# A change to a kernel

A Trainium2 kernel in Tile for eight cores. Each change is traced through the code before it is run; then its result is given, and at the end why.

## The inputs

From the reference program:

~~~python
kernel_name = 'mk_adaln_d1_jaxref_r4_683526'
~~~

The reference program's inputs, by name, type and shape, before any split over the cores:

~~~text
L0_attn_hidden_states: bfloat16 [8, 512, 256]
L0_attn_Wq: bfloat16 [256, 256]
L0_attn_Wk_down: bfloat16 [64, 256]
L0_attn_Wv_down: bfloat16 [64, 256]
L0_attn_q_to_latent: bfloat16 [16, 16, 64]
L0_attn_v_up: bfloat16 [16, 64, 16]
L0_attn_Wout: bfloat16 [256, 256]
L0_ffn_gate_w: bfloat16 [16, 256]
L0_ffn_up_w: bfloat16 [16, 1024, 256]
L0_ffn_up_b: bfloat16 [16, 1024]
L0_ffn_gw: bfloat16 [16, 1024, 256]
L0_ffn_gb: bfloat16 [16, 1024]
L0_ffn_down_w: bfloat16 [16, 256, 1024]
L0_ffn_down_b: bfloat16 [16, 256]
L0_ffn_sh_gate_w: bfloat16 [512, 256]
L0_ffn_sh_up_w: bfloat16 [512, 256]
L0_ffn_sh_down_w: bfloat16 [256, 512]
L0_c: bfloat16 [8, 256]
L0_wmod: bfloat16 [256, 1536]
~~~

## The kernel

This version passes the check below.

~~~python
import numpy as np
from concourse import mybir
import concourse.bass as bass
from concourse.libnrt import CoreAddress, get_dma_mask_from_physical, logical_to_physical_core_id
AF = mybir.ActivationFunctionType
ALU = mybir.AluOpType
AX = mybir.AxisListType
BF = mybir.dt.bfloat16
F16 = mybir.dt.float16
F32 = mybir.dt.float32
I32 = mybir.dt.int32
G8 = [list(range(8))]
NP = 4
LIMIT = 55.0
GRID = [-90.0, -17.0, -8.0, -4.0, -2.0, -1.0, 0.0, 0.25, 0.5, 0.75, 1.0, 1.25, 1.5, 2.0, 4.0, 8.0, 17.5]
def input_shard_spec():
    c = ("core_a", "core_b", "hbm")
    return {
        "L0_attn_hidden_states": (c, None, None),
        "L0_c": (c, None),
        "L0_ffn_up_w": (c, None, None),
        "L0_ffn_up_b": (c, None),
        "L0_ffn_gw": (c, None, None),
        "L0_ffn_gb": (c, None),
        "L0_ffn_down_w": (c, None, None),
        "L0_ffn_down_b": (c, None),
    }
def _pack(cols, dt):
    off, parts, o = {}, [], 0
    for n, a in cols.items():
        off[n] = (o, a.shape[1])
        o += a.shape[1]
        parts.append(a)
    return np.ascontiguousarray(np.concatenate(parts, 1)).astype(dt), off
def _consts():
    p = np.arange(128)
    c, e, k = p // 32, (p // 16) % 2, p % 16
    e2, b2 = p // 64, p % 64
    early = {
    }
    early["hms"] = 0.125 * ((p // 16)[:, None] == np.arange(8)[None])
    early["hm"] = ((p // 16)[:, None] == np.arange(32)[None]).astype(float)
    h = {}
    h["comb"] = ((e[:, None] == e[None]) & (k[:, None] == k[None])).astype(float)
    h["combh"] = -0.5 * h["comb"]
    h["esum"] = ((e[:, None] == e[None]) & (c[:, None] == 0)).astype(float)
    h["tri"] = ((e2[:, None] == e2[None]) & (b2[:, None] < b2[None])).astype(float)
    h["blk1"] = (e2[:, None] == e2[None]).astype(float)
    h["iota"] = np.tile(np.arange(512.0)[None], (128, 1))
    h["sid"] = np.repeat((p[:, None] + 128 * np.arange(4)[None]), 64, axis=1).astype(float)
    s4 = np.zeros((128, 32))
    for r in range(4):
        s4[r] = (np.arange(32) // 16) == (r % 2)
    h["sel4"] = s4
    h["blkb"] = (64.0 * b2)[:, None]
    f = {}
    f["pick"] = ((c[:, None] == 0) & (k[:, None] == 0) & (e[:, None] == e2[None])).astype(float)
    hh = np.arange(16)
    f["selq"] = (p[:, None] == 32 * (hh // 8) + hh % 8).astype(float)
    f["selk"] = (p[:, None] == 64 + 32 * (hh // 8) + hh % 8).astype(float)
    g = np.array(GRID)
    w = g[1:] - g[:-1]
    dlo = np.concatenate([[g[0]], g[1:16] - g[:15]])
    dst = np.concatenate([[w[0]], w[1:] - w[:-1]])
    f["tab"] = np.stack([dlo[k], dst[k]], 1)
    f["thr0"] = g[k][:, None]
    f["kv"] = (k / 16.0)[:, None]
    f["stepv"] = np.tile(np.array([1.0 / 16**n for n in range(1, NP)])[None], (128, 1))
    return _pack(early, np.float32), _pack(h, np.float16), _pack(f, np.float32)
def kernel(tc, ins, outs):
    nc = tc.nc
    V, S, P, T = nc.vector, nc.scalar, nc.gpsimd, nc.tensor
    I = {k.replace("L0_attn_", "").replace("L0_ffn_", "").replace("L0_", ""): v for k, v in ins.items()}
    out = outs[0]
    (etab, eoff), (htab, hoff), (ftab, foff) = _consts()
    edram = nc.inline_tensor(etab)
    hdr = nc.inline_tensor(htab)
    fdr = nc.inline_tensor(ftab)
    pid = nc.gpsimd.partition_id()
    with (
        tc.sbuf_pool(name="w", bufs=1) as W,
        tc.sbuf_pool(name="wk", bufs=2) as K2,
        tc.sbuf_pool(name="ex", bufs=4) as EX,
        tc.sbuf_pool(name="sl", bufs=1) as K1,
        tc.sbuf_pool(name="gx", bufs=8) as GX,
        tc.psum_pool(name="big", bufs=2) as PB,
        tc.psum_pool(name="sm", bufs=2) as PA,
        tc.psum_pool(name="cx", bufs=2) as PC,
        tc.tile_pool(name="dr", bufs=1, space=bass.MemoryType.DRAM) as DR,
    ):
        def big(dt=F32):
            return PB.tile([128, 2, 512], F32, name="big")
        def tp():
            return PA.tile([128, 1024], BF, name="tp", tag="sm")
        def acc(shape, name="acc"):
            return PA.tile(shape, F32, name=name, tag="sm")
        npair = [0]
        def pair():
            npair[0] += 1
            if npair[0] % 3:
                b = big()
                return b[:, 0, :], b[:, 1, :]
            a0 = PC.tile([128, 512], F32, name="cxa", tag="cx")
            a1 = PC.tile([128, 512], F32, name="cxb", tag="cx")
            return a0[:], a1[:]
        cT = W.tile([128, 2], BF, name="cT")
        mhalf = W.tile([128, 4], F32, name="mhalf")
        V.memset(mhalf[:], -0.5)
        S.activation(W.tile([1, 1], F32, name="warm")[:], mhalf[0:1, 0:1], AF.Exp)
        x = W.tile([128, 4, 256], BF, name="x")
        wmA = W.tile([128, 2, 512], BF, name="wmA")
        wmB = W.tile([128, 2, 1024], BF, name="wmB")
        wqT = W.tile([128, 2, 256], BF, name="wqT")
        wkn = W.tile([64, 256], BF, name="wkn")
        wvn = W.tile([64, 256], BF, name="wvn")
        ql = W.tile([128, 2, 64], BF, name="ql")
        vu = W.tile([64, 16, 16], BF, name="vu")
        woT = W.tile([128, 2, 256], BF, name="woT")
        won = W.tile([128, 2, 256], BF, name="won")
        xT = W.tile([128, 2, 512], BF, name="xT")
        gwb = W.tile([128, 2, 16], BF, name="gwb")
        gw2n = W.tile([2, 256], BF, name="gw2n")
        biT = W.tile([128, 2, 16], BF, name="biT")
        ctE = W.tile([128, etab.shape[1]], F32, name="ctE")
        ctH = W.tile([128, htab.shape[1]], F16, name="ctH")
        ctF = W.tile([128, ftab.shape[1]], F32, name="ctF")
        hs = I["hidden_states"][0].rearrange("(a p) d -> p a d", p=128)
        wmd = I["wmod"].rearrange("(k p) j -> p k j", p=128)
        nc.sync.dma_start(out=x[:], in_=hs)
        with nc.allow_non_contiguous_dma(reason="256 elements"):
            nc.scalar.dma_start(out=cT[:], in_=I["c"].rearrange("o (k p) -> p (o k)", p=128))
        nc.scalar.dma_start(out=wmA[:], in_=wmd[:, :, 0:512])
        nc.sync.dma_start(out=ql[:], in_=I["q_to_latent"].rearrange("h d l -> (h d) l").rearrange("(k p) l -> p k l", p=128))
        nc.sync.dma_start(out=wkn[:], in_=I["Wk_down"][:, :])
        nc.sync.dma_start_transpose(wqT[:], I["Wq"][:, :])
        nc.gpsimd.dma_start(out=vu[:], in_=I["v_up"].rearrange("h l d -> l h d"))
        nc.sync.dma_start(out=ctE[:], in_=edram[:])
        nc.sync.dma_start(out=wvn[:], in_=I["Wv_down"][:, :])
        nc.sync.dma_start(out=wmB[:], in_=wmd[:, :, 512:1536])
        nc.sync.dma_start_transpose(woT[:], I["Wout"][:, :])
        nc.sync.dma_start_transpose(gwb[:], I["gate_w"][:, :])
        nc.sync.dma_start(out=won[:], in_=I["Wout"].rearrange("(k p) h -> p k h", p=128))
        nc.sync.dma_start_transpose(xT[:], I["hidden_states"][0])
        def cf(n):
            if n in eoff:
                o, wd = eoff[n]
                return ctE[:, o:o + wd]
            o, wd = foff[n]
            return ctF[:, o:o + wd]
        def ch(n):
            o, wd = hoff[n]
            return ctH[:, o:o + wd]
        upT = [W.tile([128, 2, 1024], BF, name=f"upT{e}") for e in range(2)]
        gnT = [W.tile([128, 2, 1024], BF, name=f"gnT{e}") for e in range(2)]
        dnT = [W.tile([128, 8, 256], BF, name=f"dnT{e}") for e in range(2)]
        sgT = W.tile([128, 2, 512], BF, name="sgT")
        suT = W.tile([128, 2, 512], BF, name="suT")
        sdT = W.tile([128, 4, 256], BF, name="sdT")
        nc.sync.dma_start(out=ctF[:], in_=fdr[:])
        nc.sync.dma_start(out=ctH[:], in_=hdr[:])
        nc.sync.dma_start_transpose(sgT[:], I["sh_gate_w"][:, :])
        nc.sync.dma_start_transpose(suT[:], I["sh_up_w"][:, :])
        nc.sync.dma_start_transpose(sdT[:], I["sh_down_w"][:, :])
        nc.sync.dma_start_transpose(biT[:, 0:1, :], I["up_b"].rearrange("e (f p) -> (e f) p", p=128))
        nc.sync.dma_start_transpose(biT[:, 1:2, :], I["gb"].rearrange("e (f p) -> (e f) p", p=128))
        for e in range(2):
            nc.sync.dma_start_transpose(gnT[e][:], I["gw"][e])
            nc.sync.dma_start_transpose(upT[e][:], I["up_w"][e])
            nc.sync.dma_start_transpose(dnT[e][:], I["down_w"][e])
        dbr = W.tile([1, 512], BF, name="dbr")
        nc.sync.dma_start(out=dbr[:], in_=I["down_b"].rearrange("(o e) d -> o (e d)", o=1))
        dd = DR.tile([4096, 256], BF, name="dd")
        idb = W.tile([128, 128], BF, name="idb")
        idf = W.tile([128, 128], F32, name="idf")
        P.memset(idb[:], 0.0)
        P.affine_select(out=idb[:], in_=idb[:], pattern=[[-1, 128]], compare_op=ALU.not_equal, fill=1.0, base=0, channel_multiplier=1)
        P.tensor_copy(idf[:], idb[:])
        onef = W.tile([128, 128], F32, name="onef")
        P.memset(onef[:], 1.0)
        ones = W.tile([1, 128], BF, name="ones")
        V.memset(ones[:], 1.0)
        cf32 = W.tile([128, 2], F32, name="cf32")
        V.tensor_copy(cf32[:], cT[:])
        ce = W.tile([128, 2], F32, name="ce")
        S.activation(ce[:], cf32[:], AF.Exp, scale=-1.0)
        V.tensor_scalar(ce[:], ce[:], 1.0, None, op0=ALU.add)
        V.reciprocal(ce[:], ce[:])
        scf = W.tile([128, 2], F32, name="scf")
        V.tensor_tensor(scf[:], cf32[:], ce[:], op=ALU.mult)
        scT = W.tile([128, 2, 2], BF, name="scT")
        V.tensor_copy(scT[:, :, 0], scf[:])
        V.tensor_tensor(scT[:, :, 1], scf[:], scT[:, :, 0], op=ALU.subtract)
        mod = W.tile([128, 12], F32, name="mod")
        modp = W.tile([128, 12], F32, name="modp")
        def modcols(lo, n, src):
            pm = acc([128, 12, 2])
            for j in range(n):
                for k in range(2):
                    T.matmul(pm[:, j, :], lhsT=src[:, k, j * 128:(j + 1) * 128], rhs=scT[:, k, :], start=(k == 0), stop=(k == 1))
            V.reduce_sum(mod[:, lo:lo + n], pm[:, 0:n, :], axis=AX.X)
            V.tensor_scalar(modp[:, lo:lo + n], mod[:, lo:lo + n], 1.0, None, op0=ALU.add)
        modcols(0, 4, wmA)
        def guard4(dst, src, half):
            V.tensor_scalar(half, src, 0.0, 0.5, op0=ALU.is_ge, op1=ALU.subtract)
            V.tensor_tensor(dst, src, half, op=ALU.mult)
            V.scalar_tensor_tensor(dst, dst, 0.125, half, op0=ALU.max, op1=ALU.mult)
        gaG = W.tile([128, 256], F32, name="gaG")
        sbB = W.tile([128, 256], F32, name="sbB")
        cbB = W.tile([128, 256], F32, name="cbB")
        gbG = W.tile([128, 256], F32, name="gbG")
        scB = W.tile([128, 2, 2, 128], BF, name="scB")
        def row(lo, dst):
            pb_ = acc([128, 256])
            for i in range(4):
                T.matmul(pb_[:], lhsT=scB[:, i // 2, i % 2, :], rhs=wmB[:, i // 2, lo:lo + 256], start=(i == 0), stop=(i == 3))
            if dst is cbB:
                S.activation(dst[:], pb_[:], AF.Copy, bias=1.0)
            elif dst is sbB:
                S.copy(dst[:], pb_[:])
            else:
                gbt = K2.tile([128, 256], F32, name="gbt")
                guard4(dst[:], pb_[:], gbt[:])
        def late_cols():
            modcols(4, 6, wmB[:, :, 0:768])
            V.tensor_copy(scB[:], scT[:].unsqueeze(3).to_broadcast([128, 2, 2, 128]))
        def late_ga():
            row(0, gaG)
            V.scalar_tensor_tensor(wog[:], woT[:], 4.0, gaG[:].unsqueeze(1).to_broadcast([128, 2, 256]), op0=ALU.mult, op1=ALU.mult)
        def late_b():
            row(256, sbB)
            row(512, cbB)
        def late_gb():
            row(768, gbG)
        def late_sdg():
            V.scalar_tensor_tensor(sdg[:], sdT[:], 4.0, gbG[:].unsqueeze(1).to_broadcast([128, 4, 256]), op0=ALU.mult, op1=ALU.mult)
        def transposed(dst, blocks, eng=None):
            t_ = tp()
            o = 0
            for b in blocks:
                rows, w_ = b.shape[0], b.shape[1]
                T.transpose(t_[0:w_, o:o + rows], b, idb[0:rows, 0:rows])
                o += rows
            n = blocks[0].shape[1]
            src = t_[0:n, 0:o]
            if eng is S:
                S.copy(dst, src)
            else:
                V.tensor_copy(dst, src)
        qlT = W.tile([64, 256], BF, name="qlT")
        wkf = W.tile([128, 2, 256], BF, name="wkf")
        wvf = W.tile([128, 2, 256], BF, name="wvf")
        transposed(qlT[:], [ql[:, k, :] for k in range(2)], S)
        for wn, rhs, dst in ((wkn, qlT[:], wkf), (wvn, vu[:].rearrange("p h d -> p (h d)"), wvf)):
            pf = big()[:, 0, :].rearrange("p (k n) -> p k n", k=2)
            for k in range(2):
                T.matmul(pf[:, k, :], lhsT=wn[:, k * 128:(k + 1) * 128], rhs=rhs, start=True, stop=True)
            S.copy(dst[:], pf)
        def ln_stats(src, n, mv):
            for a in range(n):
                st = K2.tile([128, 6], F32, name="st")
                V.bn_stats(st[:], src(a))
                V.bn_aggr(mv[:, a, :], st[:])
            rs = K2.tile([128, 4], F32, name="rs")
            V.tensor_scalar(rs[:, 0:n], mv[:, 0:n, 1], 1e-5, None, op0=ALU.add)
            P.tensor_tensor(rs[:, 0:n], rs[:, 0:n], mhalf[:, 0:n], op=ALU.pow)
            return rs
        mv1 = W.tile([128, 4, 2], F32, name="mv1")
        rs1 = ln_stats(lambda a: x[:, a, :], 4, mv1)
        xn = W.tile([128, 4, 256], BF, name="xn")
        for a in range(4):
            V.tensor_scalar(xn[:, a, :], x[:, a, :], mv1[:, a, 0:1], rs1[:, a:a + 1], op0=ALU.subtract, op1=ALU.mult)
        hT = W.tile([128, 2, 512], BF, name="hT")
        tph = tp()
        for k in range(2):
            for a in range(4):
                T.transpose(tph[:, k * 512 + a * 128:k * 512 + (a + 1) * 128], xn[:, a, k * 128:(k + 1) * 128], idb[:])
        V.tensor_scalar(hT[:, 0, :], tph[:, 0:512], modp[:, 2:3], mod[:, 0:1], op0=ALU.mult, op1=ALU.add)
        S.activation(hT[:, 1, :], tph[:, 512:1024], AF.Identity, scale=modp[:, 3:4], bias=mod[:, 1:2])
        QT = W.tile([128, 2, 512], BF, name="QT")
        KT = W.tile([128, 2, 512], BF, name="KT")
        def proj(wt, oc, ps_):
            for k in range(2):
                T.matmul(ps_[:], lhsT=wt[:, k, oc * 128:(oc + 1) * 128], rhs=hT[:, k, :], start=(k == 0), stop=(k == 1))
            return ps_[:]
        def cxt():
            return PC.tile([128, 512], F32, name="cxp", tag="cx")
        S.copy(QT[:, 0, :], proj(wqT, 0, cxt()))
        S.copy(KT[:, 0, :], proj(wkf, 0, cxt()))
        Qm = W.tile([128, 2, 8, 512], BF, name="Qm", tag="qa")
        lastmask, lastmm = [], []
        def mask_q(oc, h):
            lastmask[:] = [V.tensor_scalar(Qm[:, oc, h, :], QT[:, oc, :], cf("hms")[:, h:h + 1], None, op0=ALU.mult).ins]
        mask_q(0, 0)
        mask_q(0, 1)
        mask_q(0, 2)
        mask_q(0, 3)
        Va = W.tile([128, 4, 16, 17], BF, name="Va")
        vam = P.memset(Va[:, :, :, 16:17], 1.0)
        with tc.issue_after(vam.ins):
            zt = W.tile([128, 512], BF, name="zt")
            P.memset(zt[:], 0.0)
            for i in range(4):
                nc.sync.dma_start(out=dd[i * 1024:(i + 1) * 1024, :].rearrange("(p b a) d -> p b (a d)", p=128, b=4), in_=zt[:].unsqueeze(1).to_broadcast([128, 4, 512]))
            nc.gpsimd.dma_start(out=gw2n[:], in_=I["gate_w"][bass.ds(pid * 2, 2), :])
        wog = W.tile([128, 2, 256], BF, name="wog")
        sdg = W.tile([128, 4, 256], BF, name="sdg")
        gw2T = W.tile([128, 2, 2], BF, name="gw2T")
        bif = W.tile([128, 2, 16], F32, name="bif")
        gwm = W.tile([128, 2, 16], F32, name="gwm")
        gws = W.tile([128, 2, 16], F32, name="gws")
        GH = W.tile([128, 2, 16], F32, name="GH")
        gwc = W.tile([128, 2, 16], F32, name="gwc")
        gwx = W.tile([128, 2, 2, 16], BF, name="gwx")
        gac = W.tile([128, 2], F32, name="gac")
        gah = W.tile([128, 2], F32, name="gah")
        gg = W.tile([128, 2, 16], F32, name="gg")
        ggx = W.tile([128, 2, 2, 16], BF, name="ggx")
        w2x = W.tile([128, 2, 2, 16], BF, name="w2x")
        def late_small():
            for k in range(2):
                V.tensor_scalar(gwm[:, k, :], gwb[:, k, :], modp[:, 8 + k:9 + k], None, op0=ALU.mult)
                V.tensor_scalar(gws[:, k, :], gwb[:, k, :], mod[:, 6 + k:7 + k], None, op0=ALU.mult)
            pgh = acc([128, 2, 16])
            for i, g_ in enumerate((gwm, gws)):
                for k in range(2):
                    T.matmul(pgh[:, i, :], lhsT=onef[:], rhs=g_[:, k, :], start=(k == 0), stop=(k == 1))
            V.tensor_copy(GH[:], pgh[:])
            V.scalar_tensor_tensor(gwc[:], GH[:, 0, :].unsqueeze(1).to_broadcast([128, 2, 16]), -1.0 / 256, gwm[:], op0=ALU.mult, op1=ALU.add)
            V.tensor_copy(gwx[:, 0], gwc[:])
            V.tensor_tensor(gwx[:, 1], gwc[:], gwx[:, 0], op=ALU.subtract)
        def late_w2():
            guard4(gac[:], mod[:, 4:6], gah[:])
            for k in range(2):
                V.tensor_scalar(gg[:, k, :], gwc[:, k, :], gac[:, k:k + 1], 4.0, op0=ALU.mult, op1=ALU.mult)
            V.tensor_copy(ggx[:, 0], gg[:])
            V.tensor_tensor(ggx[:, 1], gg[:], ggx[:, 0], op=ALU.subtract)
            pw = acc([128, 2, 16])
            for oc in range(2):
                for i in range(4):
                    T.matmul(pw[:, oc, :], lhsT=won[:, i // 2, oc * 128:(oc + 1) * 128], rhs=ggx[:, i % 2, i // 2, :], start=(i == 0), stop=(i == 3))
            V.tensor_copy(w2x[:, 0], pw[:])
            V.tensor_tensor(w2x[:, 1], pw[:], w2x[:, 0], op=ALU.subtract)
        def late_bias():
            V.tensor_copy(bif[:], biT[:])
            transposed(gw2T[:].rearrange("p a b -> p (a b)"), [gw2n[:, k * 128:(k + 1) * 128] for k in range(2)])
        flag = W.tile([1, 1], I32, name="flag")
        E_ = mybir.EngineType
        slow = []
        def logit_bound():
            hm = W.tile([128, 32], BF, name="hm")
            V.tensor_copy(hm[:], cf("hm"))
            pn = acc([128, 512])
            for i in range(4):
                sq = K2.tile([128, 512], BF, name="sq")
                src = (QT, KT)[i // 2][:, i % 2, :]
                V.tensor_tensor(sq[:], src, src, op=ALU.mult)
                T.matmul(pn[32 * i:32 * i + 32, :], lhsT=hm[:], rhs=sq[:], start=True, stop=True, tile_position=(0, 32 * i))
            nrm = W.tile([128, 1], F32, name="nrm")
            V.reduce_max(nrm[:], pn[:], axis=AX.X)
            pnn = acc([16, 2])
            T.matmul(pnn[:, 0:1], lhsT=cf("selq"), rhs=nrm[:], start=True, stop=True)
            T.matmul(pnn[:, 1:2], lhsT=cf("selk"), rhs=nrm[:], start=True, stop=True)
            nq = W.tile([16, 2], F32, name="nq")
            V.tensor_copy(nq[:], pnn[:])
            over = W.tile([16, 1], F32, name="over")
            V.tensor_tensor(over[:], nq[:, 0:1], nq[:, 1:2], op=ALU.mult)
            V.tensor_scalar(over[:], over[:], 64.0 * LIMIT * LIMIT, None, op0=ALU.is_gt)
            pf_ = acc([1, 1])
            T.matmul(pf_[:], lhsT=onef[0:16, 0:1], rhs=over[:], start=True, stop=True)
            with nc.allow_low_precision(reason="a count of at most 16"):
                V.reduce_sum(flag[:], pf_[:], axis=AX.X)
        def behind(fn):
            def go():
                with tc.issue_after(lastmm[0]), tc.issue_after(lastmask[0]):
                    fn()
            return go
        def v_proj():
            for i in range(4):
                if i % 2 == 0:
                    pv = cxt()
                for k in range(2):
                    T.matmul(pv[:, (i % 2) * 256:(i % 2 + 1) * 256], lhsT=hT[:, k, i * 128:(i + 1) * 128], rhs=wvf[:, k, :], start=(k == 0), stop=(k == 1))
                if i % 2:
                    V.tensor_copy(Va[:, i - 1:i + 1, :, 0:16], pv[:].rearrange("p (i h d) -> p i h d", i=2, h=16))
            for h in range(4, 8):
                mask_q(0, h)
        def second_half():
            V.tensor_copy(QT[:, 1, :], proj(wqT, 1, acc([128, 512])))
            S.copy(KT[:, 1, :], proj(wkf, 1, acc([128, 512])))
            for h in range(8):
                mask_q(1, h)
        fill = [behind(v_proj), behind(second_half), behind(late_cols), behind(late_ga), behind(late_b), behind(late_small), behind(late_w2), behind(late_gb), behind(logit_bound), behind(late_bias)]
        x2 = W.tile([128, 4, 256], F32, name="x2")
        h2T = W.tile([128, 2, 512], BF, name="h2T")
        h2n = W.tile([128, 4, 256], BF, name="h2n")
        zz = W.tile([16, 2, 512], BF, name="zz")
        cls_pool, lastexp = [], []
        NOSYNC = mybir.DependencyInfo(mybir.DependencyClass.NoSync, mybir.DependencyReason.DATA)
        units = []
        for j in (3, 0, 1, 2):
            nh = min(8 // (j + 1), 8)
            us = [(oc, h0, nh) for oc in range(2) for h0 in range(0, 8, nh)]
            units += [(j, u, n == len(us) - 1) for n, u in enumerate(us)]
        def logits(j, u):
            oc, h0, nh = u
            pb = big()[:].rearrange("p b n -> p (b n)")
            for i in range(j + 1):
                step = min(nh, 4)
                for h in range(0, nh, step):
                    o = (i * nh + h) * 128
                    lastmm[:] = [T.matmul(pb[:, o:o + step * 128], lhsT=KT[:, oc, i * 128:(i + 1) * 128],
                             rhs=Qm[:, oc, h0 + h:h0 + h + step, j * 128:(j + 1) * 128], start=True, stop=True).ins]
            wd = nh * (j + 1) * 128
            eT = EX.tile([128, 1024], BF, name="eT")
            lastexp[:] = [S.activation(eT[:, 0:wd], pb[:, 0:wd], AF.Exp).ins]
            dg = eT[:, j * nh * 128:wd].rearrange("p (h t) -> p h t", h=nh)
            af = P.affine_select(out=dg, in_=dg, pattern=[[0, nh], [1, 128]], compare_op=ALU.is_ge,
                                 fill=0.0, base=0, channel_multiplier=-1)
            cls_pool[:] = [af.ins]
            return eT
        def ctx(bank):
            return bank[:, 0:272].rearrange("p (h d) -> p h d", h=16)
        def context(j, u, eT, pc):
            oc, h0, nh = u
            for hh in range(nh):
                h = 8 * oc + h0 + hh
                for i in range(j + 1):
                    o = (i * nh + hh) * 128
                    T.matmul(pc[:, h, :], lhsT=eT[:, o:o + 128], rhs=Va[:, i, h, :], start=(i == 0), stop=(i == j))
        def post(j, bank):
            pc = ctx(bank)
            ts = slice(j * 128, (j + 1) * 128)
            rec = K2.tile([128, 16], F32, name="rec")
            V.reciprocal(rec[:], pc[:, :, 16])
            hd = K2.tile([128, 16, 16], BF, name="hd")
            V.tensor_tensor(hd[:], pc[:, :, 0:16], rec[:].unsqueeze(2).to_broadcast([128, 16, 16]), op=ALU.mult)
            hdT = K2.tile([128, 2, 128], BF, name="hdT")
            hv = hd[:].rearrange("p h d -> p (h d)")
            transposed(hdT[:].rearrange("p a b -> p (a b)"), [hv[:, oc * 128:(oc + 1) * 128] for oc in range(2)])
            pa = big()[:, 0, :] if j == 2 else acc([128, 512], "pa")
            po, pz, pzt = pa[:, 0:256], pa[:, 256:272], pa[0:16, 272:400]
            for oc in range(2):
                T.matmul(po, lhsT=hdT[:, oc, :], rhs=wog[:, oc, :], start=(oc == 0), stop=(oc == 1))
            for i in range(4):
                T.matmul(pz, lhsT=xT[:, i // 2, ts], rhs=gwx[:, i % 2, i // 2, :], start=(i == 0), stop=False)
            for i in range(4):
                T.matmul(pz, lhsT=hdT[:, i // 2, :], rhs=w2x[:, i % 2, i // 2, :], start=False, stop=(i == 3))
            V.tensor_tensor(x2[:, j, :], po, x[:, j, :], op=ALU.add)
            mvj = K2.tile([128, 1, 2], F32, name="mvj")
            rs2 = ln_stats(lambda a: x2[:, j, :], 1, mvj)
            tm = K2.tile([128, 256], F32, name="tm")
            V.scalar_tensor_tensor(tm[:], x2[:, j, :], mvj[:, 0, 0:1], cbB[:], op0=ALU.subtract, op1=ALU.mult)
            zt_ = K2.tile([128, 16], F32, name="ztok")
            V.scalar_tensor_tensor(zt_[:], pz, rs2[:, 0:1], GH[:, 1, :], op0=ALU.mult, op1=ALU.add)
            V.tensor_scalar(zt_[:], zt_[:], 17.0, -90.0, op0=ALU.min, op1=ALU.max)
            T.transpose(pzt, zt_[:], idf[:])
            V.scalar_tensor_tensor(h2n[:, j, :], tm[:], rs2[:, 0:1], sbB[:], op0=ALU.mult, op1=ALU.add)
            V.tensor_copy(zz[:, 0, ts], pzt)
            V.tensor_tensor(zz[:, 1, ts], pzt, zz[:, 0, ts], op=ALU.subtract)
        AHEAD = 2
        pend, pcs, donej = [], {}, []
        def drain_one():
            j, u, last, eT = pend.pop(0)
            if j not in pcs:
                pcs[j] = PC.tile([128, 512], F32, name="pcx", tag="cx")
            context(j, u, eT, ctx(pcs[j]))
            if last:
                donej.append(j)
        for n, (j, u, last) in enumerate(units):
            if n == 16:
                with tc.high_priority():
                    slow.append(nc.values_load(flag[0:1, 0:1], engines=(E_.Pool, E_.Activation, E_.PE, E_.DVE), min_val=0, max_val=16))
            eT = logits(j, u)
            pend.append((j, u, last, eT))
            if len(pend) > AHEAD:
                drain_one()
            if fill:
                f_ = fill.pop(0)
                if f_:
                    f_()
            if donej:
                jj = donej.pop(0)
                post(jj, pcs[jj])
        while pend:
            drain_one()
        while fill:
            fill.pop(0)()
        while donej:
            jj = donej.pop(0)
            post(jj, pcs[jj])
        sil = S.activation(W.tile([1, 1], F32, name="warm2")[:], mhalf[0:1, 0:1], AF.Silu)
        tc.add_manual_dep(sil.ins, lastexp[0].name, NOSYNC, reason="Silu table behind the last exponential")
        act = W.tile([128, 4, 512], BF, name="act_s")
        def shared_T(j):
            t_ = tp()
            for k in range(2):
                T.transpose(t_[:, k * 128:(k + 1) * 128], h2n[:, j, k * 128:(k + 1) * 128], idb[:])
            S.copy(h2T[:, :, j * 128:(j + 1) * 128], t_[:, 0:256].rearrange("p (k t) -> p k t", k=2))
        def shared_f(hf, f, eng):
            cs = slice(hf * 256, hf * 256 + 256)
            pg_, pu_ = pair()
            for k in range(2):
                T.matmul(pg_[:, 0:256], lhsT=sgT[:, k, f * 128:(f + 1) * 128], rhs=h2T[:, k, cs], start=(k == 0), stop=(k == 1))
            for k in range(2):
                T.matmul(pu_[:, 0:256], lhsT=suT[:, k, f * 128:(f + 1) * 128], rhs=h2T[:, k, cs], start=(k == 0), stop=(k == 1))
            sg = K2.tile([128, 256], BF, name="sgs")
            S.activation(sg[:], pg_[:, 0:256], AF.Silu)
            if eng is P:
                us = K2.tile([128, 256], BF, name="us")
                S.copy(us[:], pu_[:, 0:256])
                P.tensor_tensor(act[:, f, cs], us[:], sg[:], op=ALU.mult)
            else:
                V.tensor_tensor(act[:, f, cs], pu_[:, 0:256], sg[:], op=ALU.mult)
        def slow_attention():
            for j in range(4):
                pc = PC.tile([128, 512], F32, name="pcx", tag="cx")
                n = (j + 1) * 128
                nh = min(8 // (j + 1), 8)
                nb = nh // 2
                for oc in range(2):
                    for h0 in range(0, 8, nh):
                        pb = big()
                        for hh in range(nh):
                            T.matmul(pb[:, hh // nb, (hh % nb) * n:(hh % nb + 1) * n], lhsT=Qm[:, oc, h0 + hh, j * 128:n], rhs=KT[:, oc, 0:n], start=True, stop=True)
                        ls = K1.tile([128, 2, 512], F32, name="ls")
                        S.activation(ls[:, :, 0:nb * n], pb[:, :, 0:nb * n], AF.Copy, scale=-1.0)
                        lv = ls[:, :, 0:nb * n].rearrange("p b (h k) -> p b h k", h=nb)
                        dv = lv[:, :, :, j * 128:n]
                        P.affine_select(out=dv, in_=dv, pattern=[[0, 2], [0, nb], [-1, 128]], compare_op=ALU.is_ge, fill=1e30, base=0, channel_multiplier=1)
                        nm = K2.tile([128, 8], F32, name="nm")
                        V.tensor_reduce(nm[:, 0:nh].rearrange("p (b h) -> p b h", b=2), lv, axis=AX.X, op=ALU.min)
                        en = K1.tile([128, 2, 512], BF, name="en")
                        for hh in range(nh):
                            hs_ = slice((hh % nb) * n, (hh % nb + 1) * n)
                            S.activation(en[:, hh // nb, hs_], ls[:, hh // nb, hs_], AF.Exp, scale=-1.0, bias=nm[:, hh:hh + 1])
                        t_ = tp()
                        for hh in range(nh):
                            for i in range(j + 1):
                                o = (hh * (j + 1) + i) * 128
                                c0 = (hh % nb) * n + i * 128
                                T.transpose(t_[:, o:o + 128], en[:, hh // nb, c0:c0 + 128], idb[:])
                        et = K1.tile([128, 1024], BF, name="et")
                        V.tensor_copy(et[:, 0:nh * n], t_[:, 0:nh * n])
                        for hh in range(nh):
                            h = 8 * oc + h0 + hh
                            for i in range(j + 1):
                                o = (hh * (j + 1) + i) * 128
                                T.matmul(ctx(pc)[:, h, :], lhsT=et[:, o:o + 128], rhs=Va[:, i, h, :], start=(i == 0), stop=(i == j))
                post(j, pc)
        with tc.If(slow[0] > 0):
            slow_attention()
        zr = W.tile([4, 8, 512], BF, name="zr")
        zb = [W.tile([128, 64], BF, name=f"zb{v}") for v in range(2)]
        hdram = DR.tile([4096, 256], BF, name="hdram")
        with tc.issue_after(cls_pool[-1]):
            P.memset(zr[:, 0, 0:1], 0.0)
        with tc.collective(replica_groups=G8, shared_outs=[zr[:], zb[0][:], zb[1][:], hdram[:]], sems=4) as cc:
            s0, s1, s3, s2 = cc.sems
            i0 = cc.remote_dma_broadcast_einops(zr[:], zz[:], remote_sem=s0, rearrange="R (S e) v t -> S (v e) R t")
            i1 = cc.remote_dma_broadcast_einops(zb[0][:], zz[:, 0, :], remote_sem=s1, rearrange="R (S e) (i j) -> S (e R i) j", sizes={"i": 8})
            i3 = cc.remote_dma_broadcast_einops(zb[1][:], zz[:, 1, :], remote_sem=s3, rearrange="R (S e) (i j) -> S (e R i) j", sizes={"i": 8})
            i2 = cc.remote_dma_broadcast_einops(hdram[:].rearrange("(r a p) d -> r a p d", r=8, a=4), h2n[:], remote_sem=s2, repeat="R p a d -> S R a p d")
            cc.wait_inc(s0, i0, acquire=[zr[:]])
            cc.wait_inc(s1, i1, acquire=[zb[0][:]])
            cc.wait_inc(s3, i3, acquire=[zb[1][:]])
            cc.wait_inc(s2, i2, acquire=[hdram[:]])
        sel4 = W.tile([4, 32], BF, name="sel4")
        with tc.issue_after(cls_pool[-1]):
            P.tensor_copy(sel4[:], ch("sel4")[0:4, :])
        ps = big()
        for hf in range(2):
            for c in range(4):
                T.matmul(ps[32 * c:32 * c + 32, hf, :], lhsT=sel4[:], rhs=zr[:, 2 * c + hf, :], start=True, stop=True, tile_position=(0, 32 * c))
        thr = W.tile([128, NP + 1], F32, name="thr")
        lo = W.tile([128, NP + 1], F32, name="lo")
        stp = W.tile([128, NP + 1], F32, name="stp")
        base = W.tile([128, NP + 1], F32, name="base")
        tcur = cf("thr0")
        j1 = W.tile([128, 512], BF, name="j1")
        j2 = W.tile([128, 512], BF, name="j2")
        for n in range(NP):
            cnt = K2.tile([128, 2], F16, name="cnt")
            V.tensor_scalar(j1[:], ps[:, 0, :], tcur, None, op0=ALU.is_ge, op1=ALU.add, accum_out=cnt[:, 0:1])
            with nc.allow_low_precision(reason="sums of 512 signs are exact in fp16"):
                sgi = S.activation(j2[:], ps[:, 1, :], AF.Sign, bias=tcur, scale=-1.0, accum_out=cnt[:, 1:2])
            pt = acc([128, 2])
            T.matmul(pt[:, 0:1], lhsT=ch("comb"), rhs=cnt[:, 0:1], start=True, stop=False)
            T.matmul(pt[:, 0:1], lhsT=ch("combh"), rhs=cnt[:, 1:2], start=False, stop=True)
            wv = K2.tile([128, 2], F16, name="wv")
            pj = acc([128, 2])
            if n == 0:
                V.scalar_tensor_tensor(wv[:], pt[:, 0:1].to_broadcast([128, 2]), -512.0, cf("tab"), op0=ALU.is_ge, op1=ALU.mult)
                esm = T.matmul(pj[:], lhsT=ch("esum"), rhs=wv[:], start=True, stop=True)
                V.tensor_copy(lo[:, 0:1], pj[:, 0:1])
                V.tensor_copy(stp[:, 0:1], pj[:, 1:2])
                V.scalar_tensor_tensor(thr[:, 1:2], stp[:, 0:1], cf("kv"), lo[:, 0:1], op0=ALU.mult, op1=ALU.add)
                V.tensor_scalar(stp[:, 1:NP], cf("stepv"), stp[:, 0:1], None, op0=ALU.mult)
                V.tensor_tensor(base[:, 0:1], lo[:, 0:1], stp[:, 1:2], op=ALU.subtract)
                V.scalar_tensor_tensor(base[:, 1:2], stp[:, 1:2], cf("kv"), base[:, 0:1], op0=ALU.mult, op1=ALU.add)
            else:
                wvi = V.tensor_scalar(wv[:, 0:1], pt[:, 0:1], -512.0, None, op0=ALU.is_ge)
                esm = T.matmul(pj[:, 0:1], lhsT=ch("esum"), rhs=wv[:, 0:1], start=True, stop=True)
                if n < NP - 1:
                    V.scalar_tensor_tensor(thr[:, n + 1:n + 2], pj[:, 0:1], stp[:, n:n + 1], base[:, 1:2], op0=ALU.mult, op1=ALU.add)
                V.scalar_tensor_tensor(lo[:, n:n + 1], pj[:, 0:1], stp[:, n:n + 1], base[:, 0:1], op0=ALU.mult, op1=ALU.add)
                if n < NP - 1:
                    V.tensor_tensor(base[:, 0:1], lo[:, n:n + 1], stp[:, n + 1:n + 2], op=ALU.subtract)
                    V.scalar_tensor_tensor(base[:, 1:2], stp[:, n + 1:n + 2], cf("kv"), base[:, 0:1], op0=ALU.mult, op1=ALU.add)
            tcur = thr[:, n + 1:n + 2]
            with tc.issue_after(esm.ins), tc.issue_after(sgi.ins):
                if n == 0:
                    for j in range(4):
                        shared_T(j)
                else:
                    for f in {1: (0, 1), 2: (2,), 3: (3,)}[n]:
                        shared_f(0, f, P)
        ed = W.tile([128, 2], F32, name="ed")
        V.tensor_copy(ed[:, 0:1], lo[:, NP - 1:NP])
        V.tensor_tensor(ed[:, 1:2], lo[:, NP - 1:NP], stp[:, NP - 1:NP], op=ALU.add)
        pe = acc([128, 2])
        T.matmul(pe[:], lhsT=cf("pick"), rhs=ed[:], start=True, stop=True)
        tlh = W.tile([128, 2], F32, name="tlh")
        tlhc = V.tensor_copy(tlh[:], pe[:])
        zs = W.tile([128, 64], F32, name="zs")
        V.tensor_tensor(zs[:], zb[0][:], zb[1][:], op=ALU.add)
        m1 = W.tile([128, 64], BF, name="m1")
        m2 = W.tile([128, 64], BF, name="m2")
        tot = W.tile([128, 2], F16, name="tot")
        V.tensor_scalar(m1[:], zs[:], tlh[:, 1:2], None, op0=ALU.is_ge, op1=ALU.add, accum_out=tot[:, 0:1])
        V.tensor_scalar(m2[:], zs[:], tlh[:, 0:1], None, op0=ALU.is_ge, op1=ALU.add, accum_out=tot[:, 1:2])
        pof = acc([128, 4])
        T.matmul(pof[:, 0:2], lhsT=ch("tri"), rhs=tot[:], start=True, stop=True)
        T.matmul(pof[:, 2:4], lhsT=ch("blk1"), rhs=tot[:], start=True, stop=True)
        of = W.tile([128, 4], F32, name="of")
        V.tensor_copy(of[:], pof[:])
        need = W.tile([128, 1], F32, name="need")
        V.tensor_scalar(need[:], of[:, 2:3], -1.0, 512.0, op0=ALU.mult, op1=ALU.add)
        c1 = W.tile([128, 64], F32, name="c1")
        c2 = W.tile([128, 64], F32, name="c2")
        zero64 = W.tile([128, 64], BF, name="zero64")
        V.memset(zero64[:], 0.0)
        V.tensor_tensor_scan(c1[:], m1[:], zero64[:], of[:, 0:1], op0=ALU.add, op1=ALU.add)
        V.tensor_tensor_scan(c2[:], m2[:], zero64[:], of[:, 1:2], op0=ALU.add, op1=ALU.add)
        V.tensor_tensor(c2[:], c2[:], c1[:], op=ALU.subtract)
        pay = W.tile([128, 2, 66], F16, name="pay")
        with tc.issue_after(tlhc.ins):
            V.memset(pay[:], 0.0)
            V.tensor_copy(pay[:, 0, 64:65], ch("blkb"))
            V.tensor_scalar(pay[:, 1, 64:65], ch("blkb"), -1.0, None, op0=ALU.mult)
        V.scalar_tensor_tensor(pay[:, 0, 0:64], c2[:], need[:], c1[:], op0=ALU.min, op1=ALU.add)
        cex = W.tile([128, 2], F32, name="cex")
        V.tensor_tensor(cex[:, 0:1], of[:, 1:2], of[:, 0:1], op=ALU.subtract)
        V.scalar_tensor_tensor(cex[:, 0:1], cex[:, 0:1], need[:], of[:, 0:1], op0=ALU.min, op1=ALU.add)
        V.tensor_copy(cex[:, 1:2], pay[:, 0, 63:64])
        V.tensor_scalar(pay[:, 1, 0:64], pay[:, 0, 0:64], -1.0, None, op0=ALU.mult)
        oh = W.tile([128, 2, 512], F16, name="oh")
        for i in range(2):
            V.tensor_scalar(oh[:, i, :], ch("iota"), cex[:, i:i + 1], None, op0=ALU.is_ge)
        idx = [W.tile([128, 4], I32, name=f"idx{e}") for e in range(2)]
        for e in range(2):
            pg = acc([128, 4, 66])
            for q in range(4):
                for i in range(2):
                    pgi = T.matmul(pg[:, q, :], lhsT=oh[64 * e:64 * e + 64, i, q * 128:(q + 1) * 128], rhs=pay[64 * e:64 * e + 64, i, :], start=(i == 0), stop=(i == 1))
            le = K2.tile([128, 4, 64], BF, name="le")
            V.tensor_tensor(le[:], pg[:, :, 0:64], ch("sid").rearrange("p (q j) -> p q j", q=4), op=ALU.is_le)
            ct = K2.tile([128, 4], F32, name="ct")
            V.reduce_sum(ct[:], le[:], axis=AX.X)
            idi = V.tensor_tensor(idx[e][:], ct[:], pg[:, :, 64], op=ALU.add)
        IOA = bass.IndirectOffsetOnAxis
        U32 = mybir.dt.uint32
        xgs = []
        gathers = []
        for e in range(2):
            for q in range(4):
                xg = GX.tile([128, 256], BF, name="xg")
                gi = P.indirect_dma_start(out=xg[:], out_offset=None, in_=hdram[:], in_offset=IOA(ap=idx[e][:, q:q + 1].bitcast(U32), axis=0))
                xgs.append(xg)
                gathers.append(gi.ins)
        bs = W.tile([128, 4, 256], F32, name="bs")
        with tc.issue_after(pgi.ins), tc.issue_after(sgi.ins), tc.issue_after(idi.ins):
            late_sdg()
            for f in range(4):
                shared_f(1, f, V)
            for a in range(4):
                pd = acc([128, 256])
                for f in range(4):
                    T.matmul(pd[:], lhsT=act[:, f, a * 128:(a + 1) * 128], rhs=sdg[:, f, :], start=(f == 0), stop=(f == 3))
                V.tensor_tensor(bs[:, a, :], pd[:], x2[:, a, :], op=ALU.add)
        xgT = [W.tile([128, 2, 512], BF, name=f"xgT{e}") for e in range(2)]
        sc = [W.tile([128, 4], F32, name=f"sc{e}") for e in range(2)]
        acb = W.tile([128, 2, 8, 512], BF, name="acb", tag="qa")
        ac = [acb[:, e] for e in range(2)]
        def gather_in(e):
            psc = acc([128, 4])
            for q in range(4):
                xg = xgs[4 * e + q]
                t_ = tp()
                for k in range(2):
                    T.transpose(t_[:, k * 128:(k + 1) * 128], xg[:, k * 128:(k + 1) * 128], idb[:])
                V.tensor_copy(xgT[e][:, :, q * 128:(q + 1) * 128], t_[:, 0:256].rearrange("p (k t) -> p k t", k=2))
            for q in range(4):
                for k in range(2):
                    T.matmul(psc[:, q:q + 1], lhsT=xgT[e][:, k, q * 128:(q + 1) * 128], rhs=gw2T[:, k, e:e + 1], start=(k == 0), stop=(k == 1))
            S.activation(sc[e][:], psc[:], AF.Tanh, scale=0.5)
            V.tensor_scalar(sc[e][:], sc[e][:], 0.5, 0.5, op0=ALU.mult, op1=ALU.add)
        def gate_up(e, f):
            if True:
                pg_, pu_ = pair()
                for k in range(2):
                    T.matmul(pg_, lhsT=gnT[e][:, k, f * 128:(f + 1) * 128], rhs=xgT[e][:, k, :], start=(k == 0), stop=(k == 1))
                for k in range(2):
                    T.matmul(pu_, lhsT=upT[e][:, k, f * 128:(f + 1) * 128], rhs=xgT[e][:, k, :], start=(k == 0), stop=(k == 1))
                sg = K2.tile([128, 512], BF, name="sg")
                S.activation(sg[:], pg_, AF.Silu, bias=bif[:, 1, e * 8 + f:e * 8 + f + 1])
                V.scalar_tensor_tensor(ac[e][:, f, :], pu_, bif[:, 0, e * 8 + f:e * 8 + f + 1], sg[:], op0=ALU.add, op1=ALU.mult)
        done0 = [[], []]
        def down(e, q):
            sc_prev = done0[e]
            if True:
                pd = acc([128, 256])
                for f in range(8):
                    T.matmul(pd[:], lhsT=ac[e][:, f, q * 128:(q + 1) * 128], rhs=dnT[e][:, f, :], start=(f == 0), stop=False)
                T.matmul(pd[:], lhsT=ones[:], rhs=dbr[:, e * 256:(e + 1) * 256], start=False, stop=True)
                eo = EX.tile([128, 256], BF, name="eo")
                V.tensor_scalar(eo[:], pd[:], sc[e][:, q:q + 1], None, op0=ALU.mult)
                sct = P.indirect_dma_start(out=dd[:], out_offset=IOA(ap=idx[e][:, q:q + 1].bitcast(U32), axis=0), in_=eo[:], in_offset=None,
                                           compute_op=ALU.add, oob_is_err=True)
                for p_ in sc_prev:
                    tc.declare_no_dep(sct.ins, p_, reason="distinct rows")
                for p_ in done0[0] if e else ():
                    tc.add_manual_dep(sct.ins, p_.name, mybir.DependencyInfo(mybir.DependencyClass.Sync, mybir.DependencyReason.DATA), reason="adds to the same rows")
                sc_prev.append(sct.ins)
        gather_in(0)
        for f in range(8):
            gate_up(0, f)
        gather_in(1)
        for f in range(8):
            gate_up(1, f)
            if f < 4:
                down(0, f)
        for q in range(4):
            down(1, q)
        ddv = dd[:].rearrange("(s a p) d -> s a p d", s=8, a=4)
        rc = [W.tile([128, 8, 256], BF, name=f"rc{a}") for a in range(4)]
        fin = [W.tile([128, 8, 256], BF, name=f"fin{a}") for a in range(4)]
        y = W.tile([128, 4, 256], BF, name="y")
        with tc.issue_after(gathers[-1]):
            for a in range(4):
                P.memset(fin[a][:], 0.0)
        with tc.collective(replica_groups=G8, shared_outs=[r[:] for r in rc + fin], sems=8) as cc:
            inc = [cc.remote_dma_broadcast_einops(rc[a][:], ddv[:, a], remote_sem=cc.sems[a], rearrange="R S p d -> S p R d") for a in range(4)]
            for trig in cc.triggers:
                for p_ in done0[1]:
                    tc.add_manual_dep(trig.ins, p_.name, mybir.DependencyInfo(mybir.DependencyClass.Sync, mybir.DependencyReason.DATA), reason="sends the summed rows")
            for a in range(4):
                cc.wait_inc(cc.sems[a], inc[a], acquire=[rc[a][:]])
            for a in range(4):
                pr = acc([128, 256])
                for r in range(8):
                    T.matmul(pr[:], lhsT=idb[:], rhs=rc[a][:, r, :], start=(r == 0), stop=(r == 7))
                tmp = K2.tile([128, 256], F32, name="tmp")
                V.scalar_tensor_tensor(tmp[:], pr[:], 4.0, gbG[:], op0=ALU.mult, op1=ALU.mult)
                V.tensor_tensor(y[:, a, :], tmp[:], bs[:, a, :], op=ALU.add)
            for arm in tc.SwitchCoreId([mybir.EngineType.Pool]):
                rank = arm.logical % 8
                first = arm.logical - rank
                dst = logical_to_physical_core_id(first, arm.node_id_4)
                to = CoreAddress.from_physical(dst)
                mask = get_dma_mask_from_physical(int(arm) % 128, dst)
                for a in range(4):
                    cc.remote_dma(fin[a][:, rank, :], y[:, a, :], remote_sem=cc.sems[4 + a], pid=to.pnc, routing_id=to.rid, dma_engine_mask=mask)
                if rank == 0:
                    total = sum(get_dma_mask_from_physical(logical_to_physical_core_id(first + r, arm.node_id_4), dst).bit_count() for r in range(8))
                    for a in range(4):
                        cc.wait_inc(cc.sems[4 + a], total, acquire=[fin[a][:]])
        for a in range(4):
            nc.sync.dma_start(out=out[:, a * 128:(a + 1) * 128, :].rearrange("b p d -> p b d"), in_=fin[a][:])
~~~

## The check

Each version is built for the chip and then run in the instruction-level simulator with its race detector on. The run must end, and the outputs must be finite and agree with the reference within bounds. A version can fail by a data race, a semaphore race, a deadlock, NaN or inf, wrong values, a read of memory that it has not written, or a refusal by the build. The simulator fills memory that was never written with NaN and refuses most reads of bytes that still belong to an earlier tile. Tile gives a tile its slot at its first write; tiles of one tag take their slots in the order in which the code first writes them, while other ready work may be reordered; a deadlock over slots is found when the kernel is built.

## Change 1, to the kernel above

~~~diff
--- before.py
+++ after.py
@@ -255,17 +255,15 @@
             for k in range(2):
                 T.matmul(pf[:, k, :], lhsT=wn[:, k * 128:(k + 1) * 128], rhs=rhs, start=True, stop=True)
             S.copy(dst[:], pf)
-        def ln_stats(src, n, mv):
+        def ln_stats(src, n, mv, rs):
             for a in range(n):
                 st = K2.tile([128, 6], F32, name="st")
                 V.bn_stats(st[:], src(a))
                 V.bn_aggr(mv[:, a, :], st[:])
-            rs = K2.tile([128, 4], F32, name="rs")
-            V.tensor_scalar(rs[:, 0:n], mv[:, 0:n, 1], 1e-5, None, op0=ALU.add)
-            P.tensor_tensor(rs[:, 0:n], rs[:, 0:n], mhalf[:, 0:n], op=ALU.pow)
-            return rs
+            P.tensor_scalar(rs, mv[:, 0:n, 1], 1e-5, -0.5, op0=ALU.add, op1=ALU.pow)
         mv1 = W.tile([128, 4, 2], F32, name="mv1")
-        rs1 = ln_stats(lambda a: x[:, a, :], 4, mv1)
+        rs1 = W.tile([128, 4], F32, name="rs1")
+        ln_stats(lambda a: x[:, a, :], 4, mv1, rs1[:])
         xn = W.tile([128, 4, 256], BF, name="xn")
         for a in range(4):
             V.tensor_scalar(xn[:, a, :], x[:, a, :], mv1[:, a, 0:1], rs1[:, a:a + 1], op0=ALU.subtract, op1=ALU.mult)
@@ -353,7 +351,7 @@
             for i in range(4):
                 sq = K2.tile([128, 512], BF, name="sq")
                 src = (QT, KT)[i // 2][:, i % 2, :]
-                V.tensor_tensor(sq[:], src, src, op=ALU.mult)
+                P.tensor_tensor(sq[:], src, src, op=ALU.mult)
                 T.matmul(pn[32 * i:32 * i + 32, :], lhsT=hm[:], rhs=sq[:], start=True, stop=True, tile_position=(0, 32 * i))
             nrm = W.tile([128, 1], F32, name="nrm")
             V.reduce_max(nrm[:], pn[:], axis=AX.X)
@@ -389,11 +387,17 @@
             S.copy(KT[:, 1, :], proj(wkf, 1, acc([128, 512])))
             for h in range(8):
                 mask_q(1, h)
-        fill = [behind(v_proj), behind(second_half), behind(late_cols), behind(late_ga), behind(late_b), behind(late_small), behind(late_w2), behind(late_gb), behind(logit_bound), behind(late_bias)]
+        fill = [behind(v_proj), behind(second_half), behind(late_cols), behind(late_ga), behind(late_b), behind(late_small), behind(late_w2), behind(logit_bound)]
         x2 = W.tile([128, 4, 256], F32, name="x2")
         h2T = W.tile([128, 2, 512], BF, name="h2T")
         h2n = W.tile([128, 4, 256], BF, name="h2n")
         zz = W.tile([16, 2, 512], BF, name="zz")
+        mv2 = W.tile([128, 4, 2], F32, name="mv2")
+        rs2 = W.tile([128, 4], F32, name="rs2")
+        def modulated(j):
+            tm = K2.tile([128, 256], F32, name="tm")
+            V.scalar_tensor_tensor(tm[:], x2[:, j, :], mv2[:, j, 0:1], cbB[:], op0=ALU.subtract, op1=ALU.mult)
+            V.scalar_tensor_tensor(h2n[:, j, :], tm[:], rs2[:, j:j + 1], sbB[:], op0=ALU.mult, op1=ALU.add)
         cls_pool, lastexp = [], []
         NOSYNC = mybir.DependencyInfo(mybir.DependencyClass.NoSync, mybir.DependencyReason.DATA)
         units = []
@@ -446,15 +450,11 @@
             for i in range(4):
                 T.matmul(pz, lhsT=hdT[:, i // 2, :], rhs=w2x[:, i % 2, i // 2, :], start=False, stop=(i == 3))
             V.tensor_tensor(x2[:, j, :], po, x[:, j, :], op=ALU.add)
-            mvj = K2.tile([128, 1, 2], F32, name="mvj")
-            rs2 = ln_stats(lambda a: x2[:, j, :], 1, mvj)
-            tm = K2.tile([128, 256], F32, name="tm")
-            V.scalar_tensor_tensor(tm[:], x2[:, j, :], mvj[:, 0, 0:1], cbB[:], op0=ALU.subtract, op1=ALU.mult)
+            ln_stats(lambda a: x2[:, j, :], 1, mv2[:, j:j + 1], rs2[:, j:j + 1])
             zt_ = K2.tile([128, 16], F32, name="ztok")
-            V.scalar_tensor_tensor(zt_[:], pz, rs2[:, 0:1], GH[:, 1, :], op0=ALU.mult, op1=ALU.add)
+            V.scalar_tensor_tensor(zt_[:], pz, rs2[:, j:j + 1], GH[:, 1, :], op0=ALU.mult, op1=ALU.add)
             V.tensor_scalar(zt_[:], zt_[:], 17.0, -90.0, op0=ALU.min, op1=ALU.max)
             T.transpose(pzt, zt_[:], idf[:])
-            V.scalar_tensor_tensor(h2n[:, j, :], tm[:], rs2[:, 0:1], sbB[:], op0=ALU.mult, op1=ALU.add)
             V.tensor_copy(zz[:, 0, ts], pzt)
             V.tensor_tensor(zz[:, 1, ts], pzt, zz[:, 0, ts], op=ALU.subtract)
         AHEAD = 2
@@ -549,6 +549,8 @@
                 post(j, pc)
         with tc.If(slow[0] > 0):
             slow_attention()
+        for j in range(4):
+            modulated(j)
         zr = W.tile([4, 8, 512], BF, name="zr")
         zb = [W.tile([128, 64], BF, name=f"zb{v}") for v in range(2)]
         hdram = DR.tile([4096, 256], BF, name="hdram")
@@ -611,6 +613,7 @@
                 if n == 0:
                     for j in range(4):
                         shared_T(j)
+                    late_bias()
                 else:
                     for f in {1: (0, 1), 2: (2,), 3: (3,)}[n]:
                         shared_f(0, f, P)
@@ -679,6 +682,7 @@
                 gathers.append(gi.ins)
         bs = W.tile([128, 4, 256], F32, name="bs")
         with tc.issue_after(pgi.ins), tc.issue_after(sgi.ins), tc.issue_after(idi.ins):
+            late_gb()
             late_sdg()
             for f in range(4):
                 shared_f(1, f, V)
~~~

### Trace

1. Hunks in order.
 - `ln_stats` takes an output `rs`. The DVE add and the Pool `tensor_tensor` pow become one `P.tensor_scalar`; the K2 tag "rs" disappears and `rs1` is a W tile [128,4].
 - `logit_bound`: the square into `sq` moves from DVE to Pool.
 - `fill` goes from ten entries to eight: `late_gb` and `late_bias` leave.
 - New W tiles `mv2` [128,4,2] and `rs2` [128,4], and a function `modulated(j)`.
 - `post`: `mvj`, the local `rs2`, `tm` and the `h2n` write leave.
 - After the `tc.If`, `modulated(0..3)` runs.
 - `late_bias()` goes into the threshold loop at n == 0 (PSUM tag "sm").
 - `late_gb()` goes before `late_sdg()` (tag "sm", K2 "gbt").

2. Shapes of `P.tensor_scalar(rs, mv[:, 0:n, 1], 1e-5, -0.5, op0=ALU.add, op1=ALU.pow)`. First call: n = 4, `rs1[:]` is [128,4] and `mv1[:, 0:4, 1]` is [128,4] with step 2. In `post` with j = 3, 0, 1, 2: `mv2[:, j:j+1]` is [128,1,2], so `mv[:, 0, :]` is [128,2] for `bn_aggr`, `mv[:, 0:1, 1]` is [128,1], and `rs2[:, j:j+1]` is [128,1]. All match.

3. Is the new operand set legal on Pool? Input and output are F32 in SBUF and both scalars are immediates; no PSUM is touched, which is the Pool prohibition the Trainium skill's page on PSUM states. The old code already ran `ALU.pow` on this engine, in the two-tensor form. Whether the scalar form takes pow there is something the Trainium skill does not say, so a small risk of refusal remains. Numerically, var + 1e-5 is positive and raised to -0.5, the same formula, so neither NaN nor a shift appears.

4. Who orders DVE's `bn_aggr` before the Pool read, and the Pool write before `xn` or `zt_`? All are tracked tile accesses: `mv1`/`mv2` from DVE to Pool, then `rs1`/`rs2` from Pool to DVE. Tile issues those semaphores. The Pool instruction reads nothing that a preceding Pool instruction wrote, so no read-after-write ordering between Q7 cores is needed. `mhalf` is still filled by `V.memset(mhalf[:], -0.5)` for the two warm activations.

5. `P.tensor_tensor(sq[:], src, src, op=ALU.mult)`: `src` is `QT[:, i, :]` for i = 0, 1 and `KT[:, i-2, :]` for i = 2, 3, all BF in SBUF, [128,512]. `QT[:, 1, :]` and `KT[:, 1, :]` are written in `second_half`, fill entry 1, before entry 7. No PSUM operand. `behind` adds edges only to `lastmm[0]` (PE) and `lastmask[0]` (DVE), so the Pool squares carry only data edges to QT and KT.

6. Can the `sq` slots close a cycle? Two slots: `sq` i = 2 waits for the matmul of i = 0, and i = 3 for that of i = 1. Those matmuls wait only for `hm`, their `sq`, the `pn` slot and earlier PE work. PE's context matmuls wait on the Pool `affine_select` of earlier units, and those wait on exponentials of logits already issued. With code order as a witness: the selects of units 0 to 7, then sq0, sq1, mm0, mm1, sq2, sq3, mm2, mm3. Nothing earlier needs a later item, so it closes.

7. Fill timing against uses. Units: j = 3 gives nh = 2 and 8 units, j = 0 gives 2, j = 1 gives 4, j = 2 gives nh = 2 and 8; 22 in all. Fill runs at n = 0..7: `late_cols` 2, `late_ga` 3, `late_b` 4, `late_small` 5, `late_w2` 6, `logit_bound` 7. With AHEAD = 2, unit 7 is drained at n = 9, so `post(3)` comes at n = 9, after `wog`, `GH`, `gwx` and `w2x` exist. At n = 16 `values_load(flag...)` follows the flag written at n = 7. Does any reader of `gbG`, `bif` or `gw2T` fall before their new places? `post` names none of them; neither does `slow_attention`. Closed by those bodies.

8. `post` now: `ln_stats(lambda a: x2[:, j, :], 1, mv2[:, j:j+1], rs2[:, j:j+1])` precedes the `zt_` line that reads `rs2[:, j:j+1]`. Since `rs2 =` is gone from `post`, the name resolves to the enclosing W tile, defined before `post` is called. `pa` is still read by the same readers; no new PSUM reader appears.

9. `modulated(j)` reads `x2[:, j, :]`, `mv2[:, j, 0:1]`, `rs2[:, j:j+1]`, `cbB` and `sbB`. The four posts run for j = 3, 0, 1, 2, the last in the trailing `while donej`, so all four columns are written before the If. If the branch runs, `post(j, pc)` rewrites x2, mv2, rs2 and zz together, and the call sits after the block, so `h2n` takes the final values in both arms. Had `h2n` been made before the If, the slow arm would have left it stale; the placement avoids that.

10. Does something read `h2n` before `modulated`? The first readers are the `i2` broadcast and `shared_T`, both later in the code. `tm` has two slots over four trips: trip 2 reuses trip 0's slot after the second DVE instruction of trip 0, on one queue with tracked edges. The `issue_after(cls_pool[-1])` users on Pool do not touch these tiles.

11. `late_bias()` at n = 0, under `issue_after(esm.ins)` and `issue_after(sgi.ins)`. Tag "sm" first writes: pt0, pj0, four `shared_T` tiles, the `late_bias` tile, pt1. The `late_bias` tile takes the slot of the third `shared_T` tile, freed by `S.copy`; pt1 takes the slot that comes free next. The new tile is freed by one DVE copy that waits only on two transposes of `gw2n`, before pt1 or pj1 needs the slot. `gw2n` and `biT` come from DMAs far earlier. `gw2T` is first read in `gather_in(0)` and `bif` in `gate_up(0, 0)`, both later. No cycle, no unwritten read.

12. `late_gb()`: `row(768, gbG)` multiplies `scB` (made in `late_cols`) by `wmB[:, i // 2, 768:1024]`, the last quarter of 1024 columns. Neither tile is in a shared tag, and nothing rewrites them. `pb_` follows pg for e = 0 and e = 1 in tag "sm": pg0 is freed by its `idi`, and `guard4` frees `pb_` after two PSUM reads, each with one PSUM input. The edges are to `pgi` (PE), `sgi` (ACT) and `idi` (DVE), all earlier and none waiting on `late_gb`. `gbG` is then read by `late_sdg()` on the next line and by the final sum. It closes there.

13. Space: W grows by three tiles of 16 to 32 bytes of data while the K2 tags "rs" and "mvj" vanish; no sum is called for. No added line touches collective semaphores or replica counts.

14. Weighing. The riskiest new access is `h2n`, now produced after the conditional block; `for j in range(4): modulated(j)` ahead of the `i2` broadcast closes it. The moved `late_gb` and `late_bias` precede their first readers, with PSUM slots turning over in code order. The only open point is Pool's scalar pow form, a possible refusal by the build, judged unlikely. A pass is the forecast.

Verdict before the run: it passes the check (chance of passing: 88 in 100).

### Result

The version was refused by the build.

~~~text
AssertionError: tensor_scalar on nc.gpsimd: op0=add and op1=pow must each be one of bypass, add, subtract, mult, max, min, is_equal, is_gt, is_ge, is_le, is_lt, the Pool engine's TENSOR_SCALAR op set (neuron-cc: NCC_IXCG966 "Instruction engine check failed (Pool)"; a bit-vector op pair is a Vector-engine-only form there, NCC_IBIR766). not_equal and the bit-vector ops run on nc.vector.tensor_scalar; divide, pow, mod and abs_max on neither engine's tensor_scalar
~~~

## Trying a fix

The build refuses `tensor_scalar on nc.gpsimd` because `op1=pow` is outside the Pool set that the message lists; `op0=add` is in it. The line is the new `P.tensor_scalar(rs, mv[:, 0:n, 1], 1e-5, -0.5, op0=ALU.add, op1=ALU.pow)` in `ln_stats`, reached first with n = 4 for `rs1`. Step 3 left this form open as a small risk and did not settle it. The passing kernel ran pow on Pool only as a two-tensor instruction against `mhalf`. The message rules pow out of `nc.vector.tensor_scalar` too, so moving the fused line to DVE cures nothing. A repair can supply the add and the power separately: a Pool `tensor_scalar` with add alone, then the Pool `tensor_tensor` pow. This keeps both on Pool, as the change intended, and mends every call of `ln_stats`. No other printed `tensor_scalar` uses pow.

~~~diff
--- before.py
+++ after.py
@@ -261,5 +261,6 @@
                 V.bn_stats(st[:], src(a))
                 V.bn_aggr(mv[:, a, :], st[:])
-            P.tensor_scalar(rs, mv[:, 0:n, 1], 1e-5, -0.5, op0=ALU.add, op1=ALU.pow)
+            P.tensor_scalar(rs, mv[:, 0:n, 1], 1e-5, None, op0=ALU.add)
+            P.tensor_tensor(rs, rs, mhalf[:, 0:n], op=ALU.pow)
         mv1 = W.tile([128, 4, 2], F32, name="mv1")
         rs1 = W.tile([128, 4], F32, name="rs1")
~~~

Add is in the listed Pool set, and the two-tensor pow with `mhalf` already built and passed. `rs` and `mhalf[:, 0:n]` are both [128,4] or [128,1]. The second instruction reads `rs` on the same partitions, and Tile tracks the dependency. No tile or slot is added. What remains is a fault hidden behind the refusal, in the moved `late_gb`, `late_bias` or `modulated`; their slots and readers follow code order, so a pass is likely. Chance of passing: 88 in 100.

The patched version passed the check.

The run confirms that splitting add from pow cures the fault for the check, and the check finds no second fault behind it; the patched version was not run on a chip. The patch gives up only the fusion into one instruction. The add could equally go back to `V.tensor_scalar`, as before the change, at the cost of its move to Pool. The moves of `late_bias`, `late_gb` and `modulated` passed together and were not tested singly.

## Why change 1 failed

The deciding rule comes from the message: an ALU op is accepted per instruction form, and Pool's `tensor_scalar` has its own list, without pow. Before the change `ln_stats` kept to it: `V.tensor_scalar` carried only the add, and the power was a `P.tensor_tensor` with `mhalf[:, 0:n]` as its second tensor, which the build accepts. Whether the operands lie in SBUF, and whether the base is positive, has no bearing on this rule.

On a chip. The build refuses this version, so no program exists and nothing reaches a chip.

The trace in hindsight. Step 3 reached the deciding line and let it go: "a small risk of refusal remains". It checked memory and dtype, then leaned on the fact that Pool already ran `ALU.pow` through `tensor_tensor`. That is a different instruction, and acceptance there says nothing about `tensor_scalar`. The printed kernel held a hint: it kept a tile `mhalf` filled with -0.5 and spent two instructions where one with immediates would do, and no `tensor_scalar` in it uses pow. That suggests the restriction without proving it. Step 14 named this as the only open point and still called it unlikely.

Step 4 says that the Pool instruction reads nothing a preceding Pool instruction wrote. In the patched version the pow does read what the Pool add wrote to `rs`. Both cover the same partitions from the same start, so each Q7 core reads its own output, and Tile tracks the access.

Step 11's count holds. With two "sm" slots the order is pt0, pj0, four `shared_T` tiles, `late_bias`, pt1, pj1; `late_bias` takes the slot of the third `shared_T` tile, pt1 that of the fourth, and pj1 that of `late_bias`.

To carry over. When a change merges two instructions into a Pool `tensor_scalar`, check each ALU op against that instruction's own set; an op accepted in Pool's `tensor_tensor`, such as pow, may be refused there.
